# First version of the wide-and-deep recommender forward kernel, written in Bass with hand-placed semaphores

A Trainium2 kernel in raw Bass, reviewed for correctness before it was run.

## The reference

~~~python
import numpy as np
import jax
import jax.numpy as jnp
def _softmax(x, axis=-1):
    return jax.nn.softmax(x, axis=axis)
def _gelu(x):
    return jax.nn.gelu(x, approximate=True)
def _silu(x):
    return jax.nn.silu(x)
def _sigmoid(x):
    return jax.nn.sigmoid(x)
def _layernorm(x, axis=-1, eps=1e-05):
    m = jnp.mean(x, axis=axis, keepdims=True)
    v = jnp.var(x, axis=axis, keepdims=True)
    return (x - m) / jnp.sqrt(v + eps)
def _scatter_add(tgt, idx, src, axis=0):
    return tgt.at[idx].add(src)
def _segment_sum(src, seg, n):
    return jax.ops.segment_sum(src, seg, n)
kernel_name = 'mk_rec_standalone_d1_rec_r8_69416d'
def setup_inputs(seed: int=0):
    np.random.seed(seed)
    _w = jnp.asarray
    def _rec_inputs():
        import jax
        import jax.numpy as jnp
        _rk = jax.random.key(seed)
        r_dense = -0.00338568 + 1.0005 * jax.random.normal(jax.random.fold_in(_rk, 1), (2048, 13), jnp.float32)
        r_s0 = jax.random.randint(jax.random.fold_in(_rk, 2), (2048,), 13, 999973, jnp.int32)
        r_s1 = jax.random.randint(jax.random.fold_in(_rk, 3), (2048,), 17, 199980, jnp.int32)
        r_s2 = jax.random.randint(jax.random.fold_in(_rk, 4), (2048,), 9, 99996, jnp.int32)
        r_s3 = jax.random.randint(jax.random.fold_in(_rk, 5), (2048,), 0, 375, jnp.int32)
        r_s4 = jax.random.randint(jax.random.fold_in(_rk, 6), (2048,), 0, 375, jnp.int32)
        r_s5 = jax.random.randint(jax.random.fold_in(_rk, 7), (2048,), 0, 1000, jnp.int32)
        r_s6 = jax.random.randint(jax.random.fold_in(_rk, 8), (2048,), 0, 500, jnp.int32)
        r_s7 = jax.random.randint(jax.random.fold_in(_rk, 9), (2048,), 0, 100, jnp.int32)
        return (r_dense, r_s0, r_s1, r_s2, r_s3, r_s4, r_s5, r_s6, r_s7)
    r_dense, r_s0, r_s1, r_s2, r_s3, r_s4, r_s5, r_s6, r_s7 = _rec_inputs()
    def _L0_rec_setup():
        import jax, jax.numpy as jnp
        import numpy as np
        B = 2048
        D = 64
        ND = 13
        VOCABS = [125000, 25000, 12500, 375, 375, 1000, 500, 100]
        H_IN = (len(VOCABS) + 1) * D
        key = jax.random.key(seed)
        ks = jax.random.split(key, 40)
        inp = {'dense': jax.random.normal(ks[0], (B, ND), jnp.float32)}
        for i, v in enumerate(VOCABS):
            inp[f's{i}'] = jax.random.randint(ks[1 + i], (B,), 0, v)
            inp[f'E{i}'] = jax.random.normal(ks[9 + i], (v, D), jnp.float32) * 0.01
            inp[f'w{i}'] = jax.random.normal(ks[17 + i], (v, 1), jnp.float32) * 0.01
        inp['wc0'] = jax.random.normal(ks[25], (VOCABS[3] * VOCABS[4], 1), jnp.float32) * 0.01
        inp['wc1'] = jax.random.normal(ks[26], (VOCABS[5] * VOCABS[6], 1), jnp.float32) * 0.01
        inp['Wd_deep'] = jax.random.normal(ks[27], (ND, D), jnp.float32) * 0.05
        inp['Wd_wide'] = jax.random.normal(ks[28], (ND, 1), jnp.float32) * 0.05
        inp['W1'] = jax.random.normal(ks[29], (H_IN, 512), jnp.float32) * 0.02
        inp['W2'] = jax.random.normal(ks[30], (512, 256), jnp.float32) * 0.02
        inp['W3'] = jax.random.normal(ks[31], (256, 1), jnp.float32) * 0.02
        inp['bias'] = jnp.zeros((1, 1), jnp.float32)
        return inp
    _L0_rec_all = _L0_rec_setup()
    _L0_rec_in = {k: v for k, v in _L0_rec_all.items() if k in ('E0', 'E1', 'E2', 'E3', 'E4', 'E5', 'E6', 'E7', 'w0', 'w1', 'w2', 'w3', 'w4', 'w5', 'w6', 'w7', 'wc0', 'wc1', 'Wd_deep', 'Wd_wide', 'W1', 'W2', 'W3', 'bias')}
    del _L0_rec_all
    return {'r_dense': r_dense, 'r_s0': r_s0, 'r_s1': r_s1, 'r_s2': r_s2, 'r_s3': r_s3, 'r_s4': r_s4, 'r_s5': r_s5, 'r_s6': r_s6, 'r_s7': r_s7, 'L0_rec_E0': _L0_rec_in['E0'], 'L0_rec_E1': _L0_rec_in['E1'], 'L0_rec_E2': _L0_rec_in['E2'], 'L0_rec_E3': _L0_rec_in['E3'], 'L0_rec_E4': _L0_rec_in['E4'], 'L0_rec_E5': _L0_rec_in['E5'], 'L0_rec_E6': _L0_rec_in['E6'], 'L0_rec_E7': _L0_rec_in['E7'], 'L0_rec_w0': _L0_rec_in['w0'], 'L0_rec_w1': _L0_rec_in['w1'], 'L0_rec_w2': _L0_rec_in['w2'], 'L0_rec_w3': _L0_rec_in['w3'], 'L0_rec_w4': _L0_rec_in['w4'], 'L0_rec_w5': _L0_rec_in['w5'], 'L0_rec_w6': _L0_rec_in['w6'], 'L0_rec_w7': _L0_rec_in['w7'], 'L0_rec_wc0': _L0_rec_in['wc0'], 'L0_rec_wc1': _L0_rec_in['wc1'], 'L0_rec_Wd_deep': _L0_rec_in['Wd_deep'], 'L0_rec_Wd_wide': _L0_rec_in['Wd_wide'], 'L0_rec_W1': _L0_rec_in['W1'], 'L0_rec_W2': _L0_rec_in['W2'], 'L0_rec_W3': _L0_rec_in['W3'], 'L0_rec_bias': _L0_rec_in['bias']}
def reference(r_dense, r_s0, r_s1, r_s2, r_s3, r_s4, r_s5, r_s6, r_s7, L0_rec_E0, L0_rec_E1, L0_rec_E2, L0_rec_E3, L0_rec_E4, L0_rec_E5, L0_rec_E6, L0_rec_E7, L0_rec_w0, L0_rec_w1, L0_rec_w2, L0_rec_w3, L0_rec_w4, L0_rec_w5, L0_rec_w6, L0_rec_w7, L0_rec_wc0, L0_rec_wc1, L0_rec_Wd_deep, L0_rec_Wd_wide, L0_rec_W1, L0_rec_W2, L0_rec_W3, L0_rec_bias):
    import jax
    import jax.numpy as jnp
    def _L0_rec_ref(dense, s0, s1, s2, s3, s4, s5, s6, s7, E0, E1, E2, E3, E4, E5, E6, E7, w0, w1, w2, w3, w4, w5, w6, w7, wc0, wc1, Wd_deep, Wd_wide, W1, W2, W3, bias):
        import jax, jax.numpy as jnp
        import numpy as np
        B = 2048
        D = 64
        ND = 13
        VOCABS = [125000, 25000, 12500, 375, 375, 1000, 500, 100]
        H_IN = (len(VOCABS) + 1) * D
        S = [s0, s1, s2, s3, s4, s5, s6, s7]
        E = [E0, E1, E2, E3, E4, E5, E6, E7]
        w = [w0, w1, w2, w3, w4, w5, w6, w7]
        wide = dense @ Wd_wide
        for si, wi in zip(S, w):
            wide = wide + wi[si]
        wide = wide + wc0[S[3] * VOCABS[4] + S[4]]
        wide = wide + wc1[S[5] * VOCABS[6] + S[6]]
        deep_in = jnp.concatenate([dense @ Wd_deep] + [Ei[si] for Ei, si in zip(E, S)], axis=1)
        h = jax.nn.relu(deep_in @ W1)
        h = jax.nn.relu(h @ W2)
        deep = h @ W3
        return bias + deep + wide
    y = _L0_rec_ref(r_dense, r_s0, r_s1, r_s2, r_s3, r_s4, r_s5, r_s6, r_s7, L0_rec_E0, L0_rec_E1, L0_rec_E2, L0_rec_E3, L0_rec_E4, L0_rec_E5, L0_rec_E6, L0_rec_E7, L0_rec_w0, L0_rec_w1, L0_rec_w2, L0_rec_w3, L0_rec_w4, L0_rec_w5, L0_rec_w6, L0_rec_w7, L0_rec_wc0, L0_rec_wc1, L0_rec_Wd_deep, L0_rec_Wd_wide, L0_rec_W1, L0_rec_W2, L0_rec_W3, L0_rec_bias)
    return y
_drawn_inputs = setup_inputs
def setup_inputs(seed=0):
    import zlib
    import numpy as np
    out = dict(_drawn_inputs(seed))
    spreads = {}
    factors = {'L0_rec_E0': 8.0,
     'L0_rec_E1': 8.0,
     'L0_rec_E2': 8.0,
     'L0_rec_E3': 8.0,
     'L0_rec_E4': 8.0,
     'L0_rec_E5': 8.0,
     'L0_rec_E6': 8.0,
     'L0_rec_E7': 8.0,
     'L0_rec_Wd_deep': 7.114,
     'L0_rec_W1': 5.509,
     'L0_rec_W2': 5.635,
     'L0_rec_W3': 5.254,
     'L0_rec_w0': 22.994,
     'L0_rec_w1': 7.08,
     'L0_rec_w2': 8.0,
     'L0_rec_w3': 8.0,
     'L0_rec_w4': 8.0,
     'L0_rec_w5': 8.0,
     'L0_rec_w6': 8.0,
     'L0_rec_w7': 8.0,
     'L0_rec_wc0': 8.0,
     'L0_rec_wc1': 8.0}
    for name, (base, spread) in spreads.items():
        noise = np.random.default_rng([zlib.crc32(name.encode()), seed]).standard_normal(out[name].shape)
        drawn = base * np.exp(spread * noise) if base else spread * noise
        out[name] = jnp.asarray(drawn.astype(out[name].dtype))
    for name, factor in factors.items():
        out[name] = (out[name] * factor).astype(out[name].dtype)
    return out
~~~

## The kernel

A first version; none has passed the check yet.

The kernel scores 2048 rows. Three large tables are gathered by indirect DMA, and five small ones are looked up by one-hot matmuls against an exact three-way bf16 split of the table. The dense projection is folded into the first layer as Wd_deep times W1. It is carried, with the wide dense weight, as a stacked bf16 product of 117 rows that opens layers one and three. Each loop trip handles a pair of 512-row blocks so that gather, lookup, transposes and the MLP overlap across engines.

~~~python
import numpy as np
import concourse.bass as bass
from concourse import mybir
from contextlib import ExitStack
P = 128
BATCH = 2048
D = 64
ND = 13
VOCABS = [125000, 25000, 12500, 375, 375, 1000, 500, 100]
H1, H2 = 512, 256
GATHERED = [0, 1, 2]
LOOKED_UP = [3, 4, 5, 6, 7]
FIELDS = GATHERED + LOOKED_UP
NG, NL, NF = len(GATHERED), len(LOOKED_UP), len(FIELDS)
ROW = D + 1
CROSSES = [(3, 4), (5, 6)]
NX = len(CROSSES)
SPLIT = 3
TILES = BATCH // P
BLOCK = 512
BT = BLOCK // P
BLOCKS = BATCH // BLOCK
PAIRS = BLOCKS // 2
PT = 2 * BT
CHUNKS = [-(-VOCABS[f] // P) for f in LOOKED_UP]
CHUNK0 = [sum(CHUNKS[:i]) for i in range(NL)]
NCH = sum(CHUNKS)
FGROUPS = [list(range(i, min(i + 2, NL))) for i in range(0, NL, 2)]
NGR = len(FGROUPS)
KB = NF * D // P
M1, M2 = H1 // P, H2 // P
NROWS = SPLIT * SPLIT * ND
def program(nc, index, dense_t, big, small, wc, wd_deep_t, wd_wide, w1, w2, w3, bias, out):
    f32, bf16, f16, i32 = mybir.dt.float32, mybir.dt.bfloat16, mybir.dt.float16, mybir.dt.int32
    ALU, ACT, AX = mybir.AluOpType, mybir.ActivationFunctionType, mybir.AxisListType
    scratch = nc.dram_tensor("index_rows", (PAIRS, NL * PT * P), f16, kind="Internal").ap()
    with ExitStack() as ctx:
        def sb(name, shape, dt):
            return ctx.enter_context(nc.sbuf_tensor(name, shape, dt))
        def pb(name, shape):
            return ctx.enter_context(nc.psum_tensor(name, shape, f32))
        def sem(name):
            return ctx.enter_context(nc.semaphore(name))
        idx_raw = sb("idx_raw", [P, NF, TILES], i32)
        idx_f = sb("idx_f", [P, NF + NX, TILES], f32)
        idx_wrap = sb("idx_wrap", [P, NF + NX, TILES], f32)
        idx_sum = sb("idx_sum", [P, NF + NX, TILES], f32)
        vocab = sb("vocab", [P, NF + NX, TILES], f32)
        vocab_last = sb("vocab_last", [P, NF + NX, TILES], f32)
        idx_gather = sb("idx_gather", [P, NG, TILES], i32)
        idx_cross = sb("idx_cross", [P, NX, TILES], i32)
        idx_look = sb("idx_look", [P, PAIRS, NL, PT], f32)
        idx_rows = sb("idx_rows", [PAIRS * NL * PT, P], f16)
        idx_bc = sb("idx_bc", [P, PAIRS, NL, PT * P], f16)
        ident0 = sb("ident0", [P, P], f32)
        ident = sb("ident", [P, P], f32)
        row_id = sb("row_id", [P, max(CHUNKS)], f32)
        table = sb("table", [P, NCH, ROW], f32)
        table_rest = sb("table_rest", [P, NCH, ROW], f32)
        table_parts = sb("table_parts", [P, NCH, SPLIT, ROW], bf16)
        onehot = [sb(f"onehot{h}", [P, NCH, BLOCK], bf16) for h in range(2)]
        dense_sb = sb("dense_sb", [ND, BATCH], f32)
        dense_rest = sb("dense_rest", [ND, BATCH], f32)
        dense_parts = sb("dense_parts", [ND, SPLIT, BATCH], bf16)
        dense_stack = sb("dense_stack", [NROWS, BATCH], bf16)
        wd_sb = sb("wd_sb", [D, ND], f32)
        w1d_sb = sb("w1d_sb", [D, H1], f32)
        wdense = sb("wdense", [ND, H1 + 1], f32)
        wdense_rest = sb("wdense_rest", [ND, H1 + 1], f32)
        wdense_parts = sb("wdense_parts", [ND, SPLIT, H1 + 1], bf16)
        wdense_stack = sb("wdense_stack", [NROWS, H1 + 1], bf16)
        w1_sb = sb("w1_sb", [P, KB, H1], f32)
        w2_sb = sb("w2_sb", [P, M1, H2], f32)
        w3_sb = sb("w3_sb", [P, M2], f32)
        bias_sb = sb("bias_sb", [P, 1], f32)
        x = [sb(f"x{h}", [P, BT, NF * ROW], f32) for h in range(2)]
        xt = [sb(f"xt{h}", [P, KB, BLOCK], f32) for h in range(2)]
        h1 = [sb(f"h1_{h}", [P, M1, BLOCK], f32) for h in range(2)]
        h2 = [sb(f"h2_{h}", [P, M2, BLOCK], f32) for h in range(2)]
        wide = sb("wide", [P, TILES], f32)
        cross = sb("cross", [P, NX, TILES], f32)
        deep = sb("deep", [P, TILES], f32)
        cross_sum = sb("cross_sum", [P, TILES], f32)
        wide_sum = sb("wide_sum", [P, TILES], f32)
        result = sb("result", [P, TILES], f32)
        look_ps = [pb(f"look_ps{k}", [P, len(FGROUPS[k]), SPLIT, ROW]) for k in range(NGR)]
        tr_ps = [pb(f"tr_ps{k}", [P, BLOCK]) for k in range(2)]
        mm_ps = [pb(f"mm_ps{k}", [P, BLOCK]) for k in range(2)]
        deep_ps = pb("deep_ps", [P, PT])
        index_loaded = sem("index_loaded")
        table_loaded = sem("table_loaded")
        dense_loaded = sem("dense_loaded")
        wd_loaded = sem("wd_loaded")
        wide_weight_loaded = sem("wide_weight_loaded")
        w1_loaded = sem("w1_loaded")
        w23_loaded = sem("w23_loaded")
        bias_loaded = sem("bias_loaded")
        ident_zeroed = sem("ident_zeroed")
        consts_ready = sem("consts_ready")
        vocab_ready = sem("vocab_ready")
        index_ready = sem("index_ready")
        index_turned = sem("index_turned")
        index_rows_ready = sem("index_rows_ready")
        scratch_written = sem("scratch_written")
        index_spread = [sem(f"index_spread{j}") for j in range(PAIRS)]
        table_part_ready = sem("table_part_ready")
        wdense_done = sem("wdense_done")
        wdense_copied = sem("wdense_copied")
        wdense_part_ready = sem("wdense_part_ready")
        dense_part_ready = sem("dense_part_ready")
        dense_stacked = sem("dense_stacked")
        rows_gathered = [sem(f"rows_gathered{h}") for h in range(2)]
        cross_gathered = sem("cross_gathered")
        onehot_ready = sem("onehot_ready")
        looked_up = [sem(f"looked_up{h}") for h in range(2)]
        looked_up_summed = sem("looked_up_summed")
        turned = [sem(f"turned{h}") for h in range(2)]
        x_summed = [sem(f"x_summed{h}") for h in range(2)]
        turned_copied = sem("turned_copied")
        layer1_done = [sem(f"layer1_done{h}") for h in range(2)]
        layer2_done = [sem(f"layer2_done{h}") for h in range(2)]
        layer_copied = sem("layer_copied")
        deep_done = [sem(f"deep_done{h}") for h in range(2)]
        deep_copied = sem("deep_copied")
        vector_step = sem("vector_step")
        result_ready = sem("result_ready")
        result_stored = sem("result_stored")
        L1_TURN = [0, M1 + M2]
        L2_TURN = [M1, 2 * M1 + M2]
        TURNS = 2 * (M1 + M2)
        CHUNK_END = [CHUNK0[g[-1]] + CHUNKS[g[-1]] for g in FGROUPS]
        block = ctx.enter_context(nc.Block())
        @block.sync
        def _(sp):
            sp.dma_start(idx_raw[:], index).then_inc(index_loaded, 16)
            sp.dma_start(table[:], small).then_inc(table_loaded, 16)
            sp.dma_start(wd_sb[:], wd_deep_t).then_inc(wd_loaded, 16)
            sp.dma_start(w1d_sb[:], w1[0:D, :]).then_inc(wd_loaded, 16)
            sp.dma_start(wdense[:, H1:H1 + 1], wd_wide).then_inc(wide_weight_loaded, 16)
            sp.dma_start(dense_sb[:], dense_t).then_inc(dense_loaded, 16)
            sp.wait_ge(index_rows_ready, 1)
            sp.dma_start(scratch.rearrange("j (r p) -> (j r) p", p=P), idx_rows[:]).then_inc(scratch_written, 16)
            sp.wait_ge(scratch_written, 16)
            for j in range(PAIRS):
                sp.dma_start(idx_bc[:, j].rearrange("p f n -> p (f n)"),
                             scratch[j:j + 1, :].to_broadcast([P, NL * PT * P])).then_inc(index_spread[j], 16)
            for f in FIELDS:
                k = FIELDS.index(f)
                sp.dma_start(w1_sb[(k % 2) * D:(k % 2 + 1) * D, k // 2, :],
                             w1[(1 + f) * D:(2 + f) * D, :]).then_inc(w1_loaded, 16)
            sp.dma_start(w2_sb[:], w2.rearrange("(k p) n -> p k n", p=P)).then_inc(w23_loaded, 16)
            sp.dma_start(w3_sb[:], w3.rearrange("p k -> p k")).then_inc(w23_loaded, 16)
            sp.dma_start(bias_sb[:], bias.to_broadcast([P, 1])).then_inc(bias_loaded, 16)
            sp.wait_ge(dense_part_ready, SPLIT)
            sp.wait_ge(wdense_part_ready, SPLIT)
            for a in range(SPLIT):
                for b in range(SPLIT):
                    r = (a * SPLIT + b) * ND
                    sp.dma_start(dense_stack[r:r + ND, :], dense_parts[:, a, :]).then_inc(dense_stacked, 16)
                    sp.dma_start(wdense_stack[r:r + ND, :], wdense_parts[:, b, :]).then_inc(dense_stacked, 16)
            sp.wait_ge(result_ready, 1)
            sp.dma_start(out, result[:]).then_inc(result_stored, 16)
            sp.wait_ge(result_stored, 16)
        @block.gpsimd
        def _(pool):
            nc.gpsimd.memset(ident0[:], 0.0).then_inc(ident_zeroed, 1)
            nc.gpsimd.iota(row_id[:], pattern=[[P, max(CHUNKS)]], base=0, channel_multiplier=1,
                           allow_small_or_imprecise_dtypes=True).then_inc(consts_ready, 1)
            pool.wait_ge(ident_zeroed, 1)
            nc.gpsimd.affine_select(out=ident[:], in_=ident0[:], compare_op=ALU.not_equal, fill=1.0, base=0,
                                    pattern=[[-1, P]], channel_multiplier=1).then_inc(consts_ready, 1)
            pool.wait_ge(index_ready, 1)
            for b in range(BLOCKS):
                h = b % 2
                if b >= 2:
                    pool.wait_ge(turned[h], b // 2 * KB)
                    pool.wait_ge(x_summed[h], b // 2)
                for s in range(BT):
                    for g in range(NG):
                        t = b * BT + s
                        nc.gpsimd.indirect_dma_start(
                            out=x[h][:, s, g * ROW:(g + 1) * ROW], out_offset=None, in_=big[g],
                            in_offset=bass.IndirectOffsetOnAxis(ap=idx_gather[:, g, t:t + 1], axis=0),
                        ).then_inc(rows_gathered[h], 16)
            for c in range(NX):
                for t in range(TILES):
                    nc.gpsimd.indirect_dma_start(
                        out=cross[:, c, t:t + 1], out_offset=None, in_=wc[c],
                        in_offset=bass.IndirectOffsetOnAxis(ap=idx_cross[:, c, t:t + 1], axis=0),
                    ).then_inc(cross_gathered, 16)
        @block.scalar
        def _(act):
            act.wait_ge(index_turned, 1)
            nc.scalar.copy(idx_rows[:], tr_ps[0][0:PAIRS * NL * PT, 0:P]).then_inc(index_rows_ready, 1)
            act.wait_ge(wdense_done, 1)
            nc.scalar.copy(wdense[:, 0:H1], mm_ps[0][0:ND, :]).then_inc(wdense_copied, 1)
            def copy_turned(j, h, g):
                n = h * KB + g
                act.wait_ge(turned[h], j * KB + g + 1)
                if g == 0:
                    act.wait_ge(layer1_done[h], j * M1)
                nc.scalar.copy(xt[h][:, g, :], tr_ps[n % 2][:]).then_inc(turned_copied, 1)
            def relu(turn, dst):
                nc.scalar.activation(dst, mm_ps[turn % 2][:], ACT.Relu).then_inc(layer_copied, 1)
            def relu1(j, h, m):
                act.wait_ge(layer1_done[h], j * M1 + m + 1)
                if m == 0:
                    act.wait_ge(layer2_done[h], j * M2)
                relu(L1_TURN[h] + m, h1[h][:, m, :])
            def relu2(j, h, n):
                act.wait_ge(layer2_done[h], j * M2 + n + 1)
                if n == 0:
                    act.wait_ge(deep_done[h], j * BT)
                relu(L2_TURN[h] + n, h2[h][:, n, :])
            with act.Fori(0, PAIRS) as j:
                for g in range(KB):
                    copy_turned(j, 0, g)
                for m in range(M1):
                    relu1(j, 0, m)
                    copy_turned(j, 1, m)
                for n in range(M2):
                    relu2(j, 0, n)
                for m in range(M1):
                    relu1(j, 1, m)
                for n in range(M2):
                    relu2(j, 1, n)
        @block.vector
        def _(dve):
            steps = [0]
            def step(ins):
                steps[0] += 1
                ins.then_inc(vector_step, 1)
                dve.wait_ge(vector_step, steps[0])
            sizes = [VOCABS[f] for f in FIELDS] + [VOCABS[a] * VOCABS[b] for a, b in CROSSES]
            for k, v in enumerate(sizes):
                nc.vector.memset(vocab[:, k, :], float(v)).then_inc(vocab_ready, 1)
                nc.vector.memset(vocab_last[:, k, :], float(v - 1)).then_inc(vocab_ready, 1)
            dve.wait_ge(index_loaded, 16)
            step(nc.vector.tensor_copy(idx_f[:, 0:NF, :], idx_raw[:]))
            for c, (a, b) in enumerate(CROSSES):
                step(nc.vector.scalar_tensor_tensor(
                    out=idx_f[:, NF + c, :], in0=idx_f[:, FIELDS.index(a), :], scalar=float(VOCABS[b]),
                    in1=idx_f[:, FIELDS.index(b), :], op0=ALU.mult, op1=ALU.add))
            dve.wait_ge(vocab_ready, 2 * len(sizes))
            step(nc.vector.scalar_tensor_tensor(out=idx_wrap[:], in0=idx_f[:], scalar=0.0, in1=vocab[:],
                                                op0=ALU.is_lt, op1=ALU.mult))
            step(nc.vector.tensor_tensor(idx_sum[:], idx_wrap[:], idx_f[:], ALU.add))
            def clip(dst, lo, hi):
                return nc.vector.scalar_tensor_tensor(out=dst, in0=idx_sum[:, lo:hi], scalar=0.0,
                                                      in1=vocab_last[:, lo:hi], op0=ALU.max, op1=ALU.min)
            clip(idx_gather[:], 0, NG)
            for j in range(PAIRS):
                nc.vector.scalar_tensor_tensor(
                    out=idx_look[:, j], in0=idx_sum[:, NG:NF, j * PT:(j + 1) * PT], scalar=0.0,
                    in1=vocab_last[:, NG:NF, j * PT:(j + 1) * PT], op0=ALU.max, op1=ALU.min)
            clip(idx_cross[:], NF, NF + NX).then_inc(index_ready, 1)
            def split(src, rest, part, ready):
                step(nc.vector.tensor_copy(part(0), src))
                step(nc.vector.tensor_tensor(rest, src, part(0), ALU.subtract))
                step(nc.vector.tensor_copy(part(1), rest))
                nc.vector.tensor_tensor(part(2), rest, part(1), ALU.subtract).then_inc(ready, SPLIT)
            dve.wait_ge(table_loaded, 16)
            split(table[:], table_rest[:], lambda i: table_parts[:, :, i, :], table_part_ready)
            dve.wait_ge(consts_ready, 2)
            def build_onehot(j, h, chunks):
                for c in chunks:
                    i = max(k for k in range(NL) if CHUNK0[k] <= c)
                    nc.vector.tensor_scalar(
                        onehot[h][:, c, :], idx_bc[:, bass.ds(j, 1), i, h * BLOCK:(h + 1) * BLOCK],
                        row_id[:, c - CHUNK0[i]:c - CHUNK0[i] + 1], None, ALU.is_equal,
                    ).then_inc(onehot_ready, 1)
            def sum_parts(j, h, s):
                for k, group in enumerate(FGROUPS):
                    dve.wait_ge(looked_up[h], j * BT * NGR + s * NGR + k + 1)
                    nc.vector.tensor_reduce(
                        x[h][:, s, (NG + group[0]) * ROW:(NG + group[-1] + 1) * ROW].rearrange("p (f n) -> p f n", n=ROW),
                        look_ps[k][:].rearrange("p f c n -> p f n c"), AX.X, ALU.add,
                    ).then_inc(looked_up_summed, 1)
            def sum_wide(j, h):
                dve.wait_ge(rows_gathered[h], (j + 1) * (16 * NG * BT))
                dve.wait_ge(looked_up_summed, j * 2 * BT * NGR + (h + 1) * BT * NGR)
                nc.vector.tensor_reduce(wide[:, bass.ds(j * PT + h * BT, BT)],
                                        x[h][:].rearrange("p s (g n) -> p s g n", n=2 * ROW)[:, :, :, 0:2 * ROW:2 * ROW - 1],
                                        AX.XY, ALU.add).then_inc(x_summed[h], 1)
            quarter = -(-NCH // BT)
            dve.wait_ge(index_spread[0], 16)
            with dve.Fori(0, PAIRS) as j:
                dve.wait_ge(index_spread[PAIRS - 1], j * 16)
                dve.wait_ge(looked_up[0], j * BT * NGR)
                build_onehot(j, 0, range(NCH))
                dve.wait_ge(looked_up[1], j * BT * NGR)
                for s in range(BT):
                    if s == 0:
                        dve.wait_ge(turned[0], j * KB)
                    sum_parts(j, 0, s)
                    build_onehot(j, 1, range(s * quarter, min((s + 1) * quarter, NCH)))
                dve.wait_ge(turned[1], j * KB)
                for s in range(BT):
                    sum_parts(j, 1, s)
                sum_wide(j, 0)
                sum_wide(j, 1)
                for h in range(2):
                    dve.wait_ge(deep_done[h], (j + 1) * BT)
                nc.vector.tensor_copy(deep[:, bass.ds(j * PT, PT)], deep_ps[:]).then_inc(deep_copied, 1)
            dve.wait_ge(cross_gathered, 16 * NX * TILES)
            step(nc.vector.tensor_tensor(cross_sum[:], cross[:, 0, :], cross[:, 1, :], ALU.add))
            dve.wait_ge(bias_loaded, 16)
            dve.wait_ge(x_summed[1], PAIRS)
            step(nc.vector.scalar_tensor_tensor(out=wide_sum[:], in0=cross_sum[:], scalar=bias_sb[:, 0:1],
                                                in1=wide[:], op0=ALU.add, op1=ALU.add))
            dve.wait_ge(deep_copied, PAIRS)
            nc.vector.tensor_tensor(result[:], wide_sum[:], deep[:], ALU.add).then_inc(result_ready, 1)
        @block.tensor
        def _(pe):
            pe.wait_ge(consts_ready, 2)
            pe.wait_ge(index_ready, 1)
            nc.tensor.transpose(tr_ps[0][0:PAIRS * NL * PT, 0:P], idx_look[:].rearrange("p j f t -> p (j f t)"),
                                ident[:]).then_inc(index_turned, 1)
            pe.wait_ge(wd_loaded, 32)
            nc.tensor.matmul(mm_ps[0][0:ND, :], wd_sb[:], w1d_sb[:], start=True, stop=True).then_inc(wdense_done, 1)
            def look_up(j, h, s):
                for k, group in enumerate(FGROUPS):
                    n = (h * BT + s) * NGR + k
                    if s == 0:
                        pe.wait_ge(onehot_ready, j * 2 * NCH + h * NCH + CHUNK_END[k])
                    if n >= NGR:
                        pe.wait_ge(looked_up_summed, j * 2 * BT * NGR + n - NGR + 1)
                    for i in group:
                        for c in range(CHUNKS[i]):
                            last = nc.tensor.matmul(
                                look_ps[k][:, i - group[0], :, :].rearrange("p c n -> p (c n)"),
                                onehot[h][:, CHUNK0[i] + c, s * P:(s + 1) * P],
                                table_parts[:, CHUNK0[i] + c, :, :].rearrange("p c n -> p (c n)"),
                                start=c == 0, stop=c == CHUNKS[i] - 1)
                    last.then_inc(looked_up[h], 1)
            def turn(j, h, g):
                n = h * KB + g
                if g == 0:
                    pe.wait_ge(rows_gathered[h], (j + 1) * (16 * NG * BT))
                if 2 * g + 1 >= NG and (g == 0 or 2 * g - 1 < NG):
                    pe.wait_ge(looked_up_summed, j * 2 * BT * NGR + (h + 1) * BT * NGR)
                if n >= 2:
                    pe.wait_ge(turned_copied, j * 2 * KB + n - 1)
                for s in range(BT):
                    last = nc.tensor.transpose(tr_ps[n % 2][:, s * P:(s + 1) * P],
                                               x[h][:, s, 2 * g * ROW + 1:2 * g * ROW + 1 + 2 * D], ident[:])
                last.then_inc(turned[h], 1)
            def wait_bank(j, turn_):
                if turn_ >= 2:
                    pe.wait_ge(layer_copied, j * TURNS + turn_ - 1)
            def layer1(j, h, m):
                t = L1_TURN[h] + m
                wait_bank(j, t)
                nc.tensor.matmul(mm_ps[t % 2][:], wdense_stack[:, m * P:(m + 1) * P],
                                 dense_stack[:, bass.ds(j * (2 * BLOCK) + h * BLOCK, BLOCK)], start=True, stop=False)
                for g in range(KB):
                    if m == 0:
                        pe.wait_ge(turned_copied, j * 2 * KB + h * KB + g + 1)
                    last = nc.tensor.matmul(mm_ps[t % 2][:], w1_sb[:, g, m * P:(m + 1) * P], xt[h][:, g, :],
                                            start=False, stop=g == KB - 1)
                last.then_inc(layer1_done[h], 1)
            def layer2(j, h):
                for n in range(M2):
                    t = L2_TURN[h] + n
                    wait_bank(j, t)
                    for m in range(M1):
                        if n == 0:
                            pe.wait_ge(layer_copied, j * TURNS + L1_TURN[h] + m + 1)
                        last = nc.tensor.matmul(mm_ps[t % 2][:], w2_sb[:, m, n * P:(n + 1) * P], h1[h][:, m, :],
                                                start=m == 0, stop=m == M1 - 1)
                    last.then_inc(layer2_done[h], 1)
            def layer3(j, h):
                pe.wait_ge(layer_copied, j * TURNS + L2_TURN[h] + M2)
                if h == 0:
                    pe.wait_ge(deep_copied, j)
                for s in range(BT):
                    col = h * BT + s
                    nc.tensor.matmul(deep_ps[:, col:col + 1],
                                     dense_stack[:, bass.ds(j * (2 * BLOCK) + col * P, P)],
                                     wdense_stack[:, H1:H1 + 1], start=True, stop=False)
                    for m in range(M2):
                        last = nc.tensor.matmul(deep_ps[:, col:col + 1], h2[h][:, m, s * P:(s + 1) * P],
                                                w3_sb[:, m:m + 1], start=False, stop=m == M2 - 1)
                    last.then_inc(deep_done[h], 1)
            pe.wait_ge(table_part_ready, SPLIT)
            pe.wait_ge(index_rows_ready, 1)
            with pe.Fori(0, PAIRS) as j:
                for s in range(BT):
                    look_up(j, 0, s)
                for s in range(BT):
                    look_up(j, 1, s)
                    turn(j, 0, s)
                pe.wait_ge(w1_loaded, 16 * NF)
                pe.wait_ge(dense_stacked, 2 * 16 * SPLIT * SPLIT)
                for m in range(M1):
                    layer1(j, 0, m)
                    turn(j, 1, m)
                pe.wait_ge(w23_loaded, 32)
                layer2(j, 0)
                for m in range(M1):
                    layer1(j, 1, m)
                layer3(j, 0)
                layer2(j, 1)
                layer3(j, 1)
def kernel(**inputs):
    import concourse.bacc as bacc
    from concourse.bass_utils import run_bass_kernel_spmd
    a = {k: np.ascontiguousarray(v) for k, v in inputs.items()}
    table = {}
    for k, f in enumerate(FIELDS):
        row = [a[f"L0_rec_w{f}"], a[f"L0_rec_E{f}"]]
        table[f] = np.concatenate(row if k % 2 == 0 else row[::-1], axis=1)
    index = np.stack([a[f"r_s{f}"].reshape(TILES, P) for f in FIELDS])
    small = np.concatenate([np.pad(table[f], ((0, -VOCABS[f] % P), (0, 0))) for f in LOOKED_UP])
    w1 = a["L0_rec_W1"]
    arrays = {
        "index": index.transpose(2, 0, 1),
        "dense_t": a["r_dense"].T,
        "small": small.reshape(NCH, P, ROW).transpose(1, 0, 2),
        "wd_deep_t": a["L0_rec_Wd_deep"].T,
        "wd_wide": a["L0_rec_Wd_wide"],
        "w1": w1,
        "w2": a["L0_rec_W2"],
        "w3": a["L0_rec_W3"].reshape(M2, P).T,
        "bias": a["L0_rec_bias"],
    }
    for f in GATHERED:
        arrays[f"rows{f}"] = table[f]
    for c in range(NX):
        arrays[f"wc{c}"] = a[f"L0_rec_wc{c}"]
    arrays = {f"in_{k}_dram": np.ascontiguousarray(v) for k, v in arrays.items()}
    nc = bacc.Bacc("TRN2", target_bir_lowering=False, num_devices=1)
    ap = {k: nc.dram_tensor(k, v.shape, mybir.dt.from_np(v.dtype), kind="ExternalInput").ap()
          for k, v in arrays.items()}
    out = nc.dram_tensor("out_dram", (P, TILES), mybir.dt.float32, kind="ExternalOutput").ap()
    def one(name):
        return ap[f"in_{name}_dram"]
    program(nc, one("index"), one("dense_t"), [one(f"rows{f}") for f in GATHERED], one("small"),
            [one(f"wc{c}") for c in range(NX)], one("wd_deep_t"), one("wd_wide"), one("w1"), one("w2"),
            one("w3"), one("bias"), out)
    r = run_bass_kernel_spmd(nc, [arrays], core_ids=[0])
    return np.ascontiguousarray(r.results[0]["out_dram"].T).reshape(BATCH, 1)
~~~

## The check

The check is the build for the chip, then a run in the instruction-level simulator with its race detector on. The run must end, and the outputs must be finite and agree with the reference within bounds. The ways it can end:

A. it passes
B. a data race: two accesses to the same memory (SBUF, PSUM or DRAM) that nothing orders, a PSUM bank conflict among them
C. a semaphore race: a wait that different increments can meet, or an increment or clear that is not ordered with a wait and can change what the wait sees
D. deadlock or hang: instructions wait on each other for ever, whether the build finds the cycle, the simulator stops, or the run times out
E. NaN or inf turns up in an output or on the way
F. wrong values: finite, but they differ from the reference by more than the check allows
G. a read of memory that was never written or still holds another tile's data, or an access out of bounds
H. the build refuses the kernel: no space, an operand or instruction that the hardware rules do not allow, or a check of the builder such as low-precision accumulation
I. the chip stops the program with an error

## The review, before the run

**Counts of increments against waits, riskiest first.** The dense path deserves the least trust.

- SP runs `sp.wait_ge(dense_part_ready, SPLIT)` and `sp.wait_ge(wdense_part_ready, SPLIT)`, each needing 3. The only code that could raise them is `split(src, rest, part, ready)` in the Vector block, through `.then_inc(ready, SPLIT)`.
- `split` is called once, for `table`, with `table_part_ready`. No instruction on any engine increments `dense_part_ready` or `wdense_part_ready`.
- Other signs agree. `dense_loaded`, `wide_weight_loaded` and `wdense_copied` are incremented and never awaited. `dense_rest` and `wdense_rest` are never touched. `dense_parts` and `wdense_parts` are read by DMAs and written by nothing.

**Consequence, engine by engine, pair j=0.**

- SP issues its loads, the scratch round trip and the W1, W2, W3 and bias DMAs. It then stops with `dense_part_ready` at 0. The 18 stacking DMAs are never issued.
- PE finishes `look_up` for both halves and `turn(0, 0, 0..3)`. `w1_loaded` reaches 128. PE then waits for `dense_stacked` at 2·16·9 = 288, which stays at 0.
- ACT copies the four transposes and waits for `layer1_done[0]` to reach 1.
- DVE finishes both `sum_wide` calls and waits for `deep_done[0]` to reach 4.
- Pool issues block 2, since `turned[0]` = 4 and `x_summed[0]` = 1. It stops at block 3 on `turned[1]` ≥ 4, because `turn(0, 1, 0)` follows the blocked `layer1`.

All five streams are blocked, and no pending DMA can release them. The unwritten `dense_parts` is never read, because the wait stands in front of it.

**Could something fail earlier?**

- SBUF: about 196 KB per partition against roughly 208 KiB usable. It fits.
- PSUM: three `look_ps`, two `tr_ps`, two `mm_ps` and one `deep_ps` make eight tensors of at most one bank each, exactly eight banks if each takes its own.
- Index path: each dependent DVE step waits on `vector_step`, and `vocab_ready` reaches 20 as awaited. Indices are below 2^24 in fp32, and looked-up ids are below 1000, exact in f16. Safe.
- `tr_ps[0]` reuse after the index transpose is covered by `pe.wait_ge(index_rows_ready, 1)`. Safe.
- `look_ps[k]`: PE waits `looked_up_summed` ≥ n−2, the sum of the same bank's previous use. At the start of j=1, `turn(0, 1, 1)` has already waited for 24. Safe by design.
- Two chains in one look-up bank run one after the other. The second `start` clears written bits and not data, as the Trainium skill's PSUM page says, and the first chain has finished. Safe.
- `onehot[h]`: `CHUNK_END` is 6, 18, 19 against 19 increments per half. Reuse waits for `looked_up[h]`. Safe.
- `x[h]`: gathers write columns 0–194 and sums write 195–519. The next gathers wait for both `turned[h]` and `x_summed[h]`. Safe.
- `rows_gathered[h]`: 12 DMAs give 192, and only the full count is awaited. The next block's gathers come after its readers. No ambiguous wait.
- `tr_ps` rotation: n ≥ 2 waits `turned_copied` ≥ n−1, matching ACT's order 0..7. Safe.
- `mm_ps` rotation: turns 0–11 are in the same order on PE and ACT. Safe if it ran.
- Layout: alternating `[w, E]` and `[E, w]` rows make columns 2g·65+1 onward 128 contiguous embedding values, matching `w1_sb`. Columns 0 and 129 are the wide weights.

**Remaining doubts.** `build_onehot` gives a [128, 1, 512] input for a [128, 512] output, and one compute increment is 3 rather than 1. A strict builder might object to either, which would come before the hang. Neither looks likely.

Chances: A 1%, B 2%, C 1%, D 90%, E 0.5%, F 0.5%, G 1%, H 3.5%, I 0.5%.

Forecast: D.

## The result

The version deadlocked.

~~~text
DeadlockException: Deadlock detected!
simulate(): machine quiescent with 5 timeline(s) still parked — deadlock:
  core 0 I-1254: parked on SemWait { wait: SyncWait { sync_type: semaphore, id: 122, ant_name: Some("dense_stacked"), wait_mode: sem_ge_imm, wait_value: Some(288), wait_reg: None }, receive_overhead_ns: 12 }
  core 0 I-217: parked on SemWait { wait: SyncWait { sync_type: semaphore, id: 131, ant_name: Some("turned1"), wait_mode: sem_ge_imm, wait_value: Some(4), wait_reg: None }, receive_overhead_ns: 8 }
  core 0 I-382: parked on SemWait { wait: SyncWait { sync_type: semaphore, id: 135, ant_name: Some("layer1_done0"), wait_mode: sem_ge_reg, wait_value: None, wait_reg: Some("Activation_tmp_363") }, receive_overhead_ns: 4 }
  core 0 I-694: parked on SemWait { wait: SyncWait { sync_type: semaphore, id: 140, ant_name: Some("deep_done0"), wait_mode: sem_ge_reg, wait_value: None, wait_reg: Some("DVE_tmp_691") }, receive_overhead_ns: 11 }
  core 0 I-75: parked on SemWait { wait: SyncWait { sync_type: semaphore, id: 121, ant_name: Some("dense_part_ready"), wait_mode: sem_ge_imm, wait_value: Some(3), wait_reg: None }, receive_overhead_ns: 0 }
  The program has branches, so an instruction said to be still to come may never run.
  Core 0: SP is stuck at I-75 (EventSemaphore, just before kernel.py:159): dense_part_ready (Sem121) is 0 and must be >= 3. Nothing found on this core adds to it.
  Core 0: DVE is stuck at I-694 (EventSemaphore, just before kernel.py:304): deep_done0 (Sem140) is 0 and must be >= 4. PE I-1135 (Matmult, kernel.py:382) would add 1, but comes 88 instructions after I-1254, where PE is stuck; 3 more instructions would add to it.
  Core 0: PE is stuck at I-1254 (FusedRegOps, just before kernel.py:354): dense_stacked (Sem122) is 0 and must be >= 288. SP I-76 (DMACopy, kernel.py:159) would add 16, but comes 1 instruction after I-75, where SP is stuck; 17 more instructions would add to it.
  Core 0: PL is stuck at I-217 (EventSemaphore, just before kernel.py:181): turned1 (Sem131) is 0 and must be >= 4. PE I-1018 (Matmult, kernel.py:345) would add 1, but comes 12 instructions after I-1254, where PE is stuck; 3 more instructions would add to it.
  Core 0: ACT is stuck at I-382 (RegisterAlu, just before kernel.py:204): layer1_done0 (Sem135) is 0 and must be >= 1. PE I-1012 (Matmult, kernel.py:359) would add 1, but comes 7 instructions after I-1254, where PE is stuck; 3 more instructions would add to it.
~~~

## The repair

A later version passed the same check. Against the failing version:

~~~diff
--- before.py
+++ after.py
@@ -103,6 +103,8 @@
         index_rows_ready = sem("index_rows_ready")
         scratch_written = sem("scratch_written")
         index_spread = [sem(f"index_spread{j}") for j in range(PAIRS)]
+        part_rounded = sem("part_rounded")
+        rest_ready = sem("rest_ready")
         table_part_ready = sem("table_part_ready")
         wdense_done = sem("wdense_done")
         wdense_copied = sem("wdense_copied")
@@ -129,6 +131,11 @@
         L2_TURN = [M1, 2 * M1 + M2]
         TURNS = 2 * (M1 + M2)
         CHUNK_END = [CHUNK0[g[-1]] + CHUNKS[g[-1]] for g in FGROUPS]
+        splits = [
+            (table[:], table_rest[:], [table_parts[:, :, i, :] for i in range(SPLIT)], table_part_ready),
+            (dense_sb[:], dense_rest[:], [dense_parts[:, i, :] for i in range(SPLIT)], dense_part_ready),
+            (wdense[:], wdense_rest[:], [wdense_parts[:, i, :] for i in range(SPLIT)], wdense_part_ready),
+        ]
         block = ctx.enter_context(nc.Block())
         @block.sync
         def _(sp):
@@ -151,8 +158,8 @@
             sp.dma_start(w2_sb[:], w2.rearrange("(k p) n -> p k n", p=P)).then_inc(w23_loaded, 16)
             sp.dma_start(w3_sb[:], w3.rearrange("p k -> p k")).then_inc(w23_loaded, 16)
             sp.dma_start(bias_sb[:], bias.to_broadcast([P, 1])).then_inc(bias_loaded, 16)
-            sp.wait_ge(dense_part_ready, SPLIT)
-            sp.wait_ge(wdense_part_ready, SPLIT)
+            sp.wait_ge(dense_part_ready, 1)
+            sp.wait_ge(wdense_part_ready, 1)
             for a in range(SPLIT):
                 for b in range(SPLIT):
                     r = (a * SPLIT + b) * ND
@@ -194,6 +201,17 @@
             nc.scalar.copy(idx_rows[:], tr_ps[0][0:PAIRS * NL * PT, 0:P]).then_inc(index_rows_ready, 1)
             act.wait_ge(wdense_done, 1)
             nc.scalar.copy(wdense[:, 0:H1], mm_ps[0][0:ND, :]).then_inc(wdense_copied, 1)
+            for n, (src, rest, parts, _) in enumerate(splits):
+                if n == 0:
+                    act.wait_ge(table_loaded, 16)
+                if n == 1:
+                    act.wait_ge(dense_loaded, 16)
+                if n == 2:
+                    act.wait_ge(wdense_copied, 1)
+                    act.wait_ge(wide_weight_loaded, 16)
+                nc.scalar.copy(parts[0], src).then_inc(part_rounded, 1)
+                act.wait_ge(rest_ready, n + 1)
+                nc.scalar.copy(parts[1], rest).then_inc(part_rounded, 1)
             def copy_turned(j, h, g):
                 n = h * KB + g
                 act.wait_ge(turned[h], j * KB + g + 1)
@@ -254,13 +272,11 @@
                     out=idx_look[:, j], in0=idx_sum[:, NG:NF, j * PT:(j + 1) * PT], scalar=0.0,
                     in1=vocab_last[:, NG:NF, j * PT:(j + 1) * PT], op0=ALU.max, op1=ALU.min)
             clip(idx_cross[:], NF, NF + NX).then_inc(index_ready, 1)
-            def split(src, rest, part, ready):
-                step(nc.vector.tensor_copy(part(0), src))
-                step(nc.vector.tensor_tensor(rest, src, part(0), ALU.subtract))
-                step(nc.vector.tensor_copy(part(1), rest))
-                nc.vector.tensor_tensor(part(2), rest, part(1), ALU.subtract).then_inc(ready, SPLIT)
-            dve.wait_ge(table_loaded, 16)
-            split(table[:], table_rest[:], lambda i: table_parts[:, :, i, :], table_part_ready)
+            for n, (src, rest, parts, ready) in enumerate(splits):
+                dve.wait_ge(part_rounded, 2 * n + 1)
+                nc.vector.tensor_tensor(rest, src, parts[0], ALU.subtract).then_inc(rest_ready, 1)
+                dve.wait_ge(part_rounded, 2 * n + 2)
+                nc.vector.tensor_tensor(parts[2], rest, parts[1], ALU.subtract).then_inc(ready, 1)
             dve.wait_ge(consts_ready, 2)
             def build_onehot(j, h, chunks):
                 for c in chunks:
@@ -382,7 +398,7 @@
                         last = nc.tensor.matmul(deep_ps[:, col:col + 1], h2[h][:, m, s * P:(s + 1) * P],
                                                 w3_sb[:, m:m + 1], start=False, stop=m == M2 - 1)
                     last.then_inc(deep_done[h], 1)
-            pe.wait_ge(table_part_ready, SPLIT)
+            pe.wait_ge(table_part_ready, 1)
             pe.wait_ge(index_rows_ready, 1)
             with pe.Fori(0, PAIRS) as j:
                 for s in range(BT):
~~~

## Which parts matter

Each of these was run through the same check:

- the repair without its part at lines 257 to 263 (from `def split(src, rest, part, ready):`) of the failing version: failed with a data race ("RaceCondition: Single-core race (core 0) / WRITE(table_parts) without proper synchronization with prior op READ(table_parts) which is DVE instruction #31, but this WRITE is only synchronized with DVE instructions through #29. / Prior Instruction I-479 : DVE TensorTensor wait:S[vector_step]>=6 out=[dt.float32@table_rest_set:[[1235, 128], [1, 1235]]] in=[dt.float32@table_set:[[1235, 128], [1, 1235]], dt.bfloat16@table_parts_set:[[3705, 128], [195, 19], [1, 65]]] op=AluOpType.subtract  update:S[vector_step]++1")
- only the part of the repair at lines 106 to 106 (from `table_part_ready = sem("table_part_ready")`) of the failing version: deadlocked, as before
- only the part of the repair at lines 132 to 132 (from `block = ctx.enter_context(nc.Block())`) of the failing version: deadlocked, as before
- only the part of the repair at lines 154 to 155 (from `sp.wait_ge(dense_part_ready, SPLIT)`) of the failing version: deadlocked, as before
- only the part of the repair at lines 385 to 385 (from `pe.wait_ge(table_part_ready, SPLIT)`) of the failing version: deadlocked, as before
- the repair without its part at lines 154 to 155 (from `sp.wait_ge(dense_part_ready, SPLIT)`) of the failing version: deadlocked, as before

## Why

**Fault.** The dense half of the bf16 split was never written.

- SP stands at `sp.wait_ge(dense_part_ready, SPLIT)`, which needs 3, followed by `sp.wait_ge(wdense_part_ready, SPLIT)`.
- Only `split` could raise them, and it is called once, with `table_part_ready`.
- The tool agrees: `dense_part_ready (Sem121) is 0 and must be >= 3. Nothing found on this core adds to it.`
- The second wait has the same gap by the code, but SP never reaches it.

**How five engines come to rest.** In each stream the wait stands before what it would release.

- **SP:** the 18 stacking DMAs come after the wait, the first one instruction later. Each would add 16 to `dense_stacked`, so 2·16·9 = 288.
- **PE:** in trip j=0, after the look-ups and `turn(j, 0, s)`, PE waits for 288 and sees 0. Its `layer1`, `turn(j, 1, m)` and `layer3` come later.
- **ACT:** `layer1_done0` ≥ 1 is `relu1` with j=0, m=0. Its source is PE's `layer1`, 7 instructions after PE's stop.
- **DVE:** `deep_done0` ≥ 4 is `(j + 1) * BT` with j=0. Its source is `layer3`, 88 instructions after that stop.
- **Pool:** `turned1` ≥ 4 is `b // 2 * KB` with b=3. Its source is PE's second-half turns, 12 instructions after that stop.

So four engines wait, directly or through PE, for SP, and SP waits for nobody. It is a missing producer, not a cycle.

**What the repair does.** The `splits` list adds `dense_sb` and `wdense`. ACT waits for `dense_loaded`, `wdense_copied` and `wide_weight_loaded`, and writes `parts[0]` and `parts[1]`. DVE subtracts, writes `parts[2]` and increments each `ready`. `dense_parts` and `wdense_parts` are now written before SP copies them. This is a cure; dropping the waits would only have let the DMAs read unwritten memory (not run).

**What the runs of parts show.**

- The new semaphores (line 106), the list (line 132), the SP thresholds (154 to 155) and the PE threshold (385) each deadlock alone, as before. None supplies a producer.
- The repair without 154 to 155 still deadlocks. DVE now adds 1 per split, so a wait for 3 can never pass. The PE threshold is coupled in the same way; leaving it out was not run.
- The repair without 257 to 263 fails with a race on `table_parts`. The old DVE `split` then remains beside ACT's new copies of the same table. The reported read waits on `vector_step` ≥ 6, so it is the first subtract in `split`: five steps precede it, then the copy. Counted from 1 with 20 memsets, it is DVE instruction 31, and #29 is the last `clip`, which raises `index_ready`. That fits ACT's copy into `parts[0]` as the writer, ordered after DVE only through `index_ready` and PE (`index_turned`, `wdense_done`). The message does not name the writer.

**What is incidental.** Moving the rounding copies to ACT is a design choice. Changing the increment from 3 to 1 is not what cured the deadlock: in the failing run PE got past `pe.wait_ge(table_part_ready, SPLIT)`, so an increment of 3 worked in the simulator. The Trainium skill's page Trainium Kernel Development and Optimization gives compute semaphores an increment of 1, so 3 is not shown to be legal on a chip. A smaller repair would keep `split`, with an increment and waits of 1, and also call it for `dense_sb` after `dense_loaded`, and for `wdense` after `wdense_copied` and `wide_weight_loaded` (not run).

**Not settled.** ACT's and DVE's new code were not tried alone; both use names declared elsewhere in the repair. The failing run stops before any layer, so by itself it says nothing of the layers' values. The repaired version's pass does.

## On a chip

It would hang a chip too: SP waits for a count that no instruction ever raises, and the other four engines end up waiting behind it. The Trainium skill's page on debugging hangs names unsatisfiable semaphore waits as a cause of kernel hangs, and the code shows the missing increment. No chip run is shown.

## The review in hindsight

The review was right in cause and letter. The step that decided it was to look for the source of each awaited semaphore: "No instruction on any engine increments `dense_part_ready` or `wdense_part_ready`." It backed this with the reverse list: `dense_loaded`, `wide_weight_loaded` and `wdense_copied` raised but never awaited, `dense_rest` and `wdense_rest` never touched, `dense_parts` and `wdense_parts` read but never written.

It then carried the stall through each engine with numbers. All five parked waits in the tool's message match: 3 on SP, 288 on PE, `layer1_done[0]` at 1 on ACT, `deep_done[0]` at 4 on DVE, and `turned[1]` at 4 on Pool for block 3.

Its two doubts about a builder refusal, the one-hot operand shapes and the increment of 3, did not come true. The build went through, and PE passed the wait that this increment feeds. No real flaw shows in the part of the review that the run reached.

## What to carry to other kernels

In a kernel with hand-placed semaphores, list for every wait the instructions that raise that semaphore, and for every buffer read the instruction that writes it. A wait with no source, beside increments that nobody awaits, points to a missing stage. When the amount of an increment changes, change every wait on it: the repair with the old threshold of 3 still deadlocked. When a stage moves to another engine, remove the old one, since leaving both here gave a data race.
